# A change to a kernel

A Trainium2 kernel in raw Bass for eight cores. Each change is traced through the code before it is run; then its result is given, and at the end why.

## The inputs

From the reference program:

~~~python
kernel_name = 'mk_adj_resnorm_d1_adj_r2_861bd2'
_drawn_inputs = setup_inputs
def setup_inputs(seed: int=0):
    np.random.seed(seed)
    _w = jnp.asarray
    def _rec_inputs():
        import jax
        import jax.numpy as jnp
        _gk = jax.random.key(seed)
        x = -0.0001538 + 1 * jax.random.normal(jax.random.fold_in(_gk, 1), (64, 128, 384), jnp.float32)
        _a = jax.random.bernoulli(jax.random.fold_in(_gk, 2), 0.015625, (64, 128, 128))
        _a = jnp.logical_or(_a, jnp.swapaxes(_a, -1, -2))
        _a = jnp.logical_or(_a, jnp.eye(128, dtype=bool))
        _af = _a.astype(jnp.float32)
        _af = _af * jax.random.uniform(jax.random.fold_in(_gk, 3), (64, 128, 128), jnp.float32, 0.05, 4.42607)
        adj = _af
        return (x, adj)
    x, adj = _rec_inputs()
    def _L0_gnn_setup():
        import jax, jax.numpy as jnp
        import numpy as np
        NUM_HEADS = 12
        HIDDEN = 384
        HEAD = HIDDEN // NUM_HEADS
        B, N = (16, 256)
        key = jax.random.key(seed)
        ks = jax.random.split(key, 9)
        s = 0.02
        return {'x': jax.random.normal(ks[0], (B, N, HIDDEN), jnp.float32), 'spatial_encoding': jax.random.normal(ks[1], (B, N, N), jnp.float32), 'edge_encoding': jax.random.normal(ks[2], (B, N, N), jnp.float32), 'Wq': jax.random.normal(ks[3], (HIDDEN, HIDDEN), jnp.float32) * s, 'Wk': jax.random.normal(ks[4], (HIDDEN, HIDDEN), jnp.float32) * s, 'Wv': jax.random.normal(ks[5], (HIDDEN, HIDDEN), jnp.float32) * s, 'bv': jax.random.normal(ks[6], (HIDDEN,), jnp.float32) * s, 'Wo': jax.random.normal(ks[7], (HIDDEN, HIDDEN), jnp.float32) * s, 'bo': jax.random.normal(ks[8], (HIDDEN,), jnp.float32) * s}
    _L0_gnn_all = _L0_gnn_setup()
    _L0_gnn_in = {k: v for k, v in _L0_gnn_all.items() if k in ('Wq', 'Wk', 'Wv', 'bv', 'Wo', 'bo')}
    del _L0_gnn_all
    return {'x': x, 'adj': adj, 'L0_gnn_Wq': _L0_gnn_in['Wq'], 'L0_gnn_Wk': _L0_gnn_in['Wk'], 'L0_gnn_Wv': _L0_gnn_in['Wv'], 'L0_gnn_bv': _L0_gnn_in['bv'], 'L0_gnn_Wo': _L0_gnn_in['Wo'], 'L0_gnn_bo': _L0_gnn_in['bo']}
def setup_inputs(seed=0):
    import zlib
    import numpy as np
    out = dict(_drawn_inputs(seed))
    spreads = {}
    factors = {'L0_gnn_Wq': 8.0, 'L0_gnn_Wk': 8.0, 'L0_gnn_bv': 6.292, 'L0_gnn_bo': 2.988}
    for name, (base, spread) in spreads.items():
        noise = np.random.default_rng([zlib.crc32(name.encode()), seed]).standard_normal(out[name].shape)
        drawn = base * np.exp(spread * noise) if base else spread * noise
        out[name] = jnp.asarray(drawn.astype(out[name].dtype))
    for name, factor in factors.items():
        out[name] = (out[name] * factor).astype(out[name].dtype)
    return out
~~~

## The kernel

This version passes the check below. Parts that the changes do not touch are left out, as marked.

~~~python
from contextlib import ExitStack
import numpy as np
import concourse.bass as bass
import concourse.bacc as bacc
from concourse import mybir
from concourse.bass_utils import run_bass_kernel_spmd
FP32 = mybir.dt.float32
FP32R = mybir.dt.float32r
ALU = mybir.AluOpType
ACT = mybir.ActivationFunctionType
AX = mybir.AxisListType
CORES = 8
HEADS = 12
P = 128
# ... lines 15 to 24 stand in the diff
    TOK = QUAD * N
    QUADS = GRAPHS // QUAD
    RG = P // D
    CELLS = GRAPHS * CK
    BURSTS = CELLS // BURST
    SLOTS = BURST * RG
    HALF_SCALE = 0.5 * float(C) ** -0.5
    EPS = 1e-5
# ... lines 33 to 44 stand in the diff
            return ctx.enter_context(nc.sbuf_tensor(name, shape, dt))
        def ps(name):
            return ctx.enter_context(nc.psum_tensor(name, [P, 512], FP32))
        def sem(name):
            return ctx.enter_context(nc.semaphore(name))
        ident = sb("ident", [P, P])
# ... lines 51 to 54 left out
        w_hi = sb("w_hi", [P, 4, CK, C], FP32R)
        w_lo = sb("w_lo", [P, 4, CK, C], FP32R)
        x1_raw = sb("x1_raw", [P, CK, TOK])
        xT_hi = sb("xT_hi", [P, QUADS, CK, TOK], FP32R)
        xT_lo = sb("xT_lo", [P, QUADS, CK, TOK], FP32R)
# ... lines 60 to 64 left out
        neg_scores = [sb(f"neg_scores{n}", [P, SLOTS, N]) for n in range(2)]
        probs = sb("probs", [P, PROBS, RG, N])
        probsT = sb("probsT", [P, PROBS_T, RG, N])
        neg_max = [sb(f"neg_max{n}", [P, SLOTS]) for n in range(2)]
        folded = sb("folded", [P, (N // 2 + 2 * (N // 4)) * SLOTS])
        score_sum = sb("score_sum", [P, SLOTS])
# ... lines 71 to 77 stand in the diff
        bn = [sb(f"bn{n}", [P, 6]) for n in range(2)]
# ... lines 79 to 92 stand in the diff
        ps_scores = [ps(f"ps_scores{n}") for n in range(RG)]
        ps_probsT = ps("ps_probsT")
# ... lines 95 to 101 stand in the diff
        adj_loaded, xb_loaded = ([sem(f"{name}_loaded{Q}") for Q in range(QUADS)] for name in ("adj", "xb"))
        x1_loaded = sem("x1_loaded")
        stored = [sem(f"stored{n}") for n in range(Z)]
        zeros_set, consts_set = sem("zeros_set"), sem("consts_set")
# ... lines 106 to 111 stand in the diff
        k_ready, k_done = sem("k_ready"), sem("k_done")
        v_ready, v_done = sem("v_ready"), sem("v_done")
        scores_ready, biased, probs_done = sem("scores_ready"), sem("biased"), sem("probs_done")
        p_turned, pT_done, pv_done = sem("p_turned"), sem("pT_done"), sem("pv_done")
        halved, quartered = sem("halved"), sem("quartered")
        sum_done, nonzero_done = sem("sum_done"), sem("nonzero_done")
        recip_done, weight_done = sem("recip_done"), sem("weight_done")
        weight_turned, weightT_done = sem("weight_turned"), sem("weightT_done")
        o_done, o_high, o_split, last_split = sem("o_done"), sem("o_high"), sem("o_split"), sem("last_split")
# ... lines 121 to 127 stand in the diff
        def bank_left(stage):
            if stage[0] in ("v", "turn", "out"):
                return {"v": v_done, "turn": weightT_done, "out": z_done}[stage[0]], stage[1] + 1
            return (q_done if stage[0] == "q" else k_done), qk_count(*stage[1:])
        def bank_of(stage):
# ... lines 133 to 142 stand in the diff
            if b <= CK:
                return x[:, b // CK, b % CK, :]
            width = HALF * N if b < LAST else N
            return x[:, 1, 1:CK, (b - CK - 1) * HALF * N:(b - CK - 1) * HALF * N + width]
        def as_weighted(o, b):
# ... lines 148 to 155 stand in the diff
                graphs = slice(Q * QUAD, (Q + 1) * QUAD)
                sp.dma_start(adj_sb[:, graphs, :], adj[:, graphs, :]).then_inc(adj_loaded[Q], DMA)
            def load_xb(Q):
# ... lines 159 to 171 stand in the diff
            sp.dma_start(wo_raw, w_o).then_inc(wo_loaded, DMA)
            load_adj(1)
            sp.dma_start(bo_row[:, :], bo.to_broadcast([P, C])).then_inc(bo_loaded, DMA)
# ... lines 175 to 181 left out
        def _(pool):
            def add_bo(G):
                if G == 0:
                    pool.wait_ge(bo_loaded, DMA)
                if G % QUAD == 0:
                    pool.wait_ge(xb_loaded[G // QUAD], DMA)
                pool.tensor_tensor(xb[:, G, :], xb[:, G, :], bo_row[:, :], ALU.add).then_inc(xb_done, 1)
            def fold_scores(b):
                for part in range(2):
                    heads = slice(part * HALF * RG, (part + 1) * HALF * RG)
                    folds = 2 * b + part + 1
                    pool.wait_ge(biased, HALF * folds)
                    if b:
                        pool.wait_ge(quartered, folds - 2)
                    pool.tensor_tensor(half[:, heads], neg_scores[b % 2][:, heads, 0:N // 2],
                                       neg_scores[b % 2][:, heads, N // 2:N], ALU.add).then_inc(halved, 1)
                    pool.wait_ge(halved, folds)
# ... lines 199 to 207 left out
            def low_heads(b):
                pool.wait_ge(o_high, b + 1)
                pool.tensor_tensor(weighted_heads(xT_lo, b), as_weighted(oT[:, :], b),
                                   weighted_heads(xT_hi, b).bitcast(FP32), ALU.subtract).then_inc(o_split, 1)
            def normalise(G):
                n = G % 2
                pool.wait_ge(stats_done, G + 1)
# ... lines 215 to 228 stand in the diff
            pool.affine_select(out=ident[:, :], in_=ident[:, :], compare_op=ALU.not_equal, fill=1.0, base=0,
# ... lines 230 to 235 stand in the diff
            fold_scores(0)
            split_x1()
            fold_scores(1)
            low_heads(0)
            pool.wait_ge(wo_high, 1)
# ... lines 241 to 263 left out
        def _(pe):
            def warm_up(times):
                for _ in range(times):
                    pe.matmul(ps_scores[0][:, 0:N], zeros[:, :], zeros[:, :], start=True, stop=True)
            def three_pass(dst, lhs_hi, lhs_lo, rhs_hi, rhs_lo, before=None):
                for c in range(CK):
# ... lines 270 to 273 left out
                    mm = pe.matmul(dst, lhs_hi(c), rhs_lo(c), start=False, stop=(c == CK - 1))
                return mm
            def take_bank(stage):
                n = stages.index(stage)
# ... lines 278 to 314 stand in the diff
            def project_q(Q, t):
                project_q_or_k("q", Q, t)
            def project_k(Q, t):
                project_q_or_k("k", Q, t)
            def project_v(G):
                bank, Q = take_bank(("v", G)), G // QUAD
                pe.wait_ge(wv_split, 1)
                if Q:
                    pe.wait_ge(x1_split, CK)
# ... lines 324 to 340 stand in the diff
                    pe.wait_ge(consts_set, 3)
                else:
                    pe.wait_ge(pT_done, s)
                for j in range(RG):
                    mm = pe.transpose(ps_probsT[:, j * N:(j + 1) * N], probs[:, s % PROBS, j, :], ident[:, :])
                mm.then_inc(p_turned, 1)
            def probs_times_v(bank, s):
                G, t = cells[s]
                i = s % BURST
                for j in range(RG):
                    mm = pe.matmul(bank[j * D:(j + 1) * D, i * N:(i + 1) * N],
# ... lines 352 to 354 left out
            def burst_times_v(b):
                pe.wait_ge(v_done, QUAD if b < CK else GRAPHS)
                pe.wait_ge(pT_done, BURST * (b + 1))
                if b:
                    pe.wait_ge(o_done, b)
# ... lines 360 to 370 stand in the diff
                for i in range(BURST):
                    mm = turn_cell_weights(bank, i)
                mm.then_inc(weight_turned, 1)
            def turn_last_weights(part):
                pe.wait_ge(weight_done, LAST + part + 1)
                for i in range(HALF * part, HALF * (part + 1)):
                    mm = turn_cell_weights(ps_scores[part], i)
# ... lines 378 to 385 left out
            def project_out(G):
                bank, Q = take_bank(("out", G)), G // QUAD
                def before(c):
# ... lines 389 to 392 left out
                    elif G < QUAD + HALF:
                        pe.wait_ge(o_split, LAST)
                    else:
                        pe.wait_ge(last_split, G - GRAPHS + 3)
                if G == 0:
                    pe.wait_ge(wo_split, 1)
# ... lines 399 to 472 stand in the diff
        def _(act):
# ... lines 474 to 486 stand in the diff
                    .then_inc(q_done, 1)
            def exponentials(s):
                b, i = divmod(s, BURST)
                n = b % 2
                act.wait_ge(biased, s + 1)
                if s >= PROBS:
                    act.wait_ge(p_turned, s - PROBS + 1)
                if i == 0 and b >= 2:
                    act.wait_ge(recip_done, b - 1)
                for j in range(RG):
                    h = i * RG + j
                    ex = act.activation(probs[:, s % PROBS, j, :], neg_scores[n][:, h, :], ACT.Exp,
                                        bias=neg_max[n][:, h:h + 1], scale=-1.0,
                                        accum_out=prob_sum[n][:, h:h + 1])
                ex.then_inc(probs_done, 1)
            def copy_probs(s):
                act.wait_ge(p_turned, s + 1)
                if s >= PROBS_T:
                    act.wait_ge(pv_done, s - PROBS_T + 1)
                act.activation(probsT[:, s % PROBS_T, :, :].rearrange("p j n -> p (j n)"), ps_probsT[:, :],
                               ACT.Copy).then_inc(pT_done, 1)
# ... lines 508 to 574 stand in the diff
            copy_probs(15)
            exponentials(17)
# ... lines 577 to 612 stand in the diff
                dve.tensor_copy(k_sb[:, Q, t, :], bank_of(("k", Q, t))[:, :]).then_inc(k_done, 1)
            def keep_v(G):
                if G == 0:
                    dve.wait_ge(bv_loaded, DMA)
                dve.wait_ge(v_ready, G + 1)
                dve.tensor_tensor(v_sb[:, G, :], bank_of(("v", G))[:, 0:C], bv_row[:, :], ALU.add)\
                    .then_inc(v_done, 1)
            def add_bias(s):
                b, i = divmod(s, BURST)
                n, G = b % 2, cells[s][0]
                if i == 0:
                    if b in (0, CK):
                        dve.wait_ge(adj_loaded[b // CK], DMA)
# ... lines 626 to 632 stand in the diff
                                                  adj_sb[:, G, :], -2.0, NEG_INIT, ALU.add, ALU.min,
                                                  neg_max[n][:, h:h + 1])
                op.then_inc(biased, 1)
            def find_zero_rows(b):
                n = b % 2
                dve.wait_ge(quartered, 2 * (b + 1))
                dve.tensor_reduce(score_sum[:, :], quarter[n], AX.X, ALU.add).then_inc(sum_done, 1)
                dve.wait_ge(sum_done, b + 1)
                dve.tensor_tensor(nonzero[n][:, :], neg_max[n][:, :], score_sum[:, :], ALU.logical_or)\
                    .then_inc(nonzero_done, 1)
            def head_weights(b, part=0):
                n = b % 2
                heads = slice(part * HALF * RG, (part + 1) * HALF * RG) if b == LAST else slice(0, SLOTS)
                done = b + part + 1
                dve.wait_ge(probs_done, BURST * b + HALF * (part + 1) if b == LAST else BURST * (b + 1))
                dve.reciprocal(recip[:, heads], prob_sum[n][:, heads]).then_inc(recip_done, 1)
                dve.wait_ge(recip_done, done)
# ... lines 650 to 657 stand in the diff
                if b:
                    dve.wait_ge(o_split, b)
                dve.tensor_tensor(oT[:, :], ps_o[:, :], weightT[:, :], ALU.mult).then_inc(o_done, 1)
                dve.tensor_tensor(weighted_heads(xT_hi, b), as_weighted(ps_o[:, :], b), as_weighted(weightT[:, :], b),
                                  ALU.mult).then_inc(o_high, 1)
            def weigh_last(part):
                columns = slice(part * HALF * N, (part + 1) * HALF * N)
                bank = ps_o if part == 0 else ps_scores[2]
# ... lines 666 to 676 left out
            def residual(G):
                dve.wait_ge(y_ready, G + 1)
                dve.wait_ge(xb_done, G + 1)
                if G >= Z:
                    dve.wait_ge(stored[G % Z], DMA * (G // Z))
                dve.tensor_tensor(z_sb[:, G % Z, :], bank_of(("out", G))[:, 0:C], xb[:, G, :], ALU.add)\
                    .then_inc(z_done, 1)
            def statistics(G):
                n = G % 2
                dve.wait_ge(z_done, G + 1)
# ... lines 687 to 693 stand in the diff
                dve.wait_ge(rstd_done, G + 1)
                dve.tensor_scalar(z_sb[:, G % Z, :], z_sb[:, G % Z, :], mean_var[n][:, 0:1], rstd[n][:, 0:1],
                                  ALU.subtract, ALU.mult).then_inc(last_normed, 1)
# ... lines 697 to 779 stand in the diff
    out = nc.dram_tensor("out", out_shape, FP32, kind="ExternalOutput").ap()
    graph_attention_layernorm(nc, *args, out)
def kernel(x, adj, L0_gnn_Wq, L0_gnn_Wk, L0_gnn_Wv, L0_gnn_bv, L0_gnn_Wo, L0_gnn_bo):
    x, adj = np.asarray(x), np.asarray(adj)
    graphs, n, c = x.shape
    per, ck = graphs // CORES, c // P
# ... lines 786 to 793 stand in the diff
    maps = []
    for core in range(CORES):
        xc, ac = x[core * per:(core + 1) * per], adj[core * per:(core + 1) * per]
        own = {
            "x_turned": xc.reshape(per // QUAD, QUAD * n, c).transpose(0, 2, 1).reshape(per // QUAD, ck, P, QUAD * n),
# ... lines 799 to 805 left out
~~~

## The check

Each version is built for the chip and then run in the instruction-level simulator with its race detector on. The run must end, and the outputs must be finite and agree with the reference within bounds. A version can fail by a data race, a semaphore race, a deadlock, NaN or inf, wrong values, a read of memory that it has not written, or a refusal by the build. The simulator fills memory that was never written with NaN and refuses most reads of bytes that still belong to an earlier tile.

## Change 1, to the kernel above

~~~diff
--- before.py
+++ after.py
@@ -15,10 +15,10 @@
 QUAD = 4
 DMA = 16
 BURST = 4
-FIRST_WARM, SECOND_WARM = 10, 4
+WARM = 10
 PROBS, PROBS_T = 3, 8
 Z = 4
-def graph_attention_layernorm(nc, x_turned, x_rows, adj, w_first, w_third, w_v, w_o, bv, bo, out):
+def graph_attention_layernorm(nc, x_turned, x_rows, adj, w_qk, w_third, w_v, w_o, bv, bo, out):
     GRAPHS, N, C = out.shape
     D = C // HEADS
     CK = C // P
@@ -33,12 +33,13 @@
     NEG_INIT = 3.0e38
     LAST = BURSTS - 1
     HALF = BURST // 2
+    ACT_FIRST = 3
     cells = [(g, t) for t in range(CK) for g in range(QUAD)] + [(QUAD + g, 0) for g in range(QUAD)]
     cells += [(4, 1), (5, 1), (4, 2), (5, 2), (6, 1), (6, 2), (7, 1), (7, 2)]
     stages = [("q", 0, 1), ("k", 0, 1), ("q", 0, 2), ("k", 0, 2),
-              ("v", 0), ("v", 1), ("v", 2), ("v", 3), ("turn", 0), ("q", 1, 0), ("k", 1, 0), ("q", 1, 1), ("k", 1, 1),
-              ("turn", 1), ("q", 1, 2), ("k", 1, 2), ("v", 4), ("turn", 2), ("v", 5), ("v", 6), ("v", 7),
-              ("out", 0), ("turn", 3), ("out", 1), ("out", 2), ("turn", 4), ("out", 3), ("out", 4), ("out", 5),
+              ("v", 0), ("v", 1), ("v", 2), ("v", 3), ("turn", 0), ("q", 1, 0), ("k", 1, 0), ("q", 1, 1), ("turn", 1),
+              ("k", 1, 1), ("q", 1, 2), ("k", 1, 2), ("turn", 2), ("v", 4), ("v", 5), ("v", 6), ("v", 7),
+              ("turn", 3), ("out", 0), ("out", 1), ("turn", 4), ("out", 2), ("out", 3), ("out", 4), ("out", 5),
               ("out", 6), ("out", 7)]
     with ExitStack() as ctx:
         def sb(name, shape, dt=FP32):
@@ -71,7 +72,7 @@
         nonzero = [sb(f"nonzero{n}", [P, SLOTS]) for n in range(2)]
         prob_sum = [sb(f"prob_sum{n}", [P, SLOTS]) for n in range(2)]
         recip = sb("recip", [P, SLOTS])
-        weight = sb("weight", [P, SLOTS])
+        weight_rows = sb("weight_rows", [P, BURST * P])
         weightT = sb("weightT", [P, BURST * N])
         oT = sb("oT", [P, BURST * N])
         z_sb = sb("z", [P, Z, C])
@@ -79,14 +80,14 @@
         mean_var = [sb(f"mean_var{n}", [P, 2]) for n in range(2)]
         var_eps = [sb(f"var_eps{n}", [P, 1]) for n in range(2)]
         rstd = [sb(f"rstd{n}", [P, 1]) for n in range(2)]
-        shift = sb("shift", [P, 1])
+        shift = [sb(f"shift{n}", [P, 1]) for n in range(2)]
         def flat(t):
             return t[:, :, :].rearrange("p a b -> p (a b)")
         half = folded[:, 0:SLOTS * N // 2].rearrange("p (h k) -> p h k", h=SLOTS)
         quarter = [folded[:, SLOTS * (2 + n) * N // 4:SLOTS * (3 + n) * N // 4].rearrange("p (h k) -> p h k", h=SLOTS)
                    for n in range(2)]
         x0_raw = flat(neg_scores[0])[:, 0:CK * TOK].rearrange("p (c n) -> p c n", c=CK)
-        w_first_raw = flat(neg_scores[1])[:, 0:CK * 4 * P].rearrange("p (c n m) -> p c n m", c=CK, n=2)
+        w_qk_raw = flat(neg_scores[1])[:, 0:2 * CK * 2 * P].rearrange("p (t c n m) -> p t c n m", t=2, c=CK, n=2)
         w_third_raw = folded[:, 0:2 * CK * P].rearrange("p (n c m) -> p n c m", n=2, c=CK)
         wo_raw = z_sb[:, 0:CK, :]
         wv_raw = probsT[:, 4:, :, :].rearrange("p a b c -> p (a b c)")[:, 0:CK * C].rearrange("p (c m) -> p c m", c=CK)
@@ -95,7 +96,7 @@
         ps_proj = [ps(f"ps_proj{n}") for n in range(2)]
         ps_o = ps("ps_o")
         x0_loaded = [sem(f"x0_loaded{c}") for c in range(CK)]
-        w_first_loaded = [sem(f"w_first_loaded{c}") for c in range(CK)]
+        w_loaded = [[sem(f"w_loaded{t}_{c}") for c in range(CK)] for t in range(2)]
         w_third_loaded = sem("w_third_loaded")
         wv_loaded, wo_loaded = sem("wv_loaded"), sem("wo_loaded")
         bv_loaded, bo_loaded = sem("bv_loaded"), sem("bo_loaded")
@@ -106,6 +107,7 @@
         x_high, x_split = sem("x_high"), sem("x_split")
         x1_high, x1_split = sem("x1_high"), sem("x1_split")
         w_high, w_split = sem("w_high"), sem("w_split")
+        w_third_hi, w_third_split = sem("w_third_hi"), sem("w_third_split")
         wv_high, wv_split = sem("wv_high"), sem("wv_split")
         wo_high, wo_split = sem("wo_high"), sem("wo_split")
         q_ready, q_done = sem("q_ready"), sem("q_done")
@@ -121,7 +123,7 @@
         y_ready, xb_done, z_done = sem("y_ready"), sem("xb_done"), sem("z_done")
         bn_done, stats_done = sem("bn_done"), sem("stats_done")
         eps_done, rstd_done, shift_done = sem("eps_done"), sem("rstd_done"), sem("shift_done")
-        normed, last_normed = sem("normed"), sem("last_normed")
+        normed, act_normed, last_normed = sem("normed"), sem("act_normed"), sem("last_normed")
         block = ctx.enter_context(nc.Block())
         def qk_count(Q, t):
             return CK * Q + t + 1
@@ -133,10 +135,14 @@
             if stage in (("q", 0, 0), ("k", 0, 0)):
                 return ps_o if stage[0] == "q" else ps_probsT
             return ps_proj[stages.index(stage) % 2]
-        def first_columns(w, c):
-            return w[:, 0:2, c, 0:2 * P]
+        def chunk_columns(w, t, c):
+            return w[:, 0:2, c, t * P:(t + 1) * P]
         def third_columns(w):
             return w[:, 0:2, :, 2 * P:C]
+        def normalised(G):
+            if G < ACT_FIRST:
+                return normed, G + 1
+            return (act_normed, G - ACT_FIRST + 1) if G < GRAPHS - 1 else (last_normed, 1)
         def tokens(G):
             return slice(G % QUAD * N, (G % QUAD + 1) * N)
         def weighted_heads(x, b):
@@ -148,8 +154,8 @@
             return o if b <= CK else o.rearrange("p (t m) -> p t m", t=HALF)
         @block.sync
         def _(sp):
-            def load_first(c):
-                sp.dma_start(w_first_raw[:, c], w_first[c]).then_inc(w_first_loaded[c], DMA)
+            def load_w(t, c):
+                sp.dma_start(w_qk_raw[:, t, c], w_qk[t, c]).then_inc(w_loaded[t][c], DMA)
             def load_x0(c):
                 sp.dma_start(x0_raw[:, c, :], x_turned[0][c]).then_inc(x0_loaded[c], DMA)
             def load_adj(Q):
@@ -159,13 +165,15 @@
                 graphs = slice(Q * QUAD, (Q + 1) * QUAD)
                 sp.dma_start(xb[:, graphs, :], x_rows[:, graphs, :]).then_inc(xb_loaded[Q], DMA)
             def store(G):
-                sp.wait_ge(*(normed, G + 1) if G < GRAPHS - 2 else (last_normed, G - GRAPHS + 3))
+                sp.wait_ge(*normalised(G))
                 sp.dma_start(out[G], z_sb[:, G % Z, :]).then_inc(stored[G % Z], DMA)
             for c in range(CK):
                 load_x0(c)
-                load_first(c)
+                load_w(0, c)
+            for c in range(CK):
+                load_w(1, c)
+            load_adj(0)
             sp.dma_start(w_third_raw, w_third).then_inc(w_third_loaded, DMA)
-            load_adj(0)
             sp.dma_start(wv_raw, w_v).then_inc(wv_loaded, DMA)
             sp.dma_start(bv_row[:, :], bv.to_broadcast([P, C])).then_inc(bv_loaded, DMA)
             sp.dma_start(x1_raw[:, :, :], x_turned[1].rearrange("c p n -> p c n")).then_inc(x1_loaded, DMA)
@@ -215,14 +223,18 @@
                 pool.tensor_scalar(var_eps[n][:, :], mean_var[n][:, 1:2], 1.0, EPS, ALU.mult, ALU.add)\
                     .then_inc(eps_done, 1)
                 pool.wait_ge(eps_done, G + 1)
+                if G >= ACT_FIRST + 2:
+                    pool.wait_ge(act_normed, G - ACT_FIRST - 1)
                 pool.tensor_tensor(rstd[n][:, :], var_eps[n][:, :], minus_half[:, :], ALU.pow).then_inc(rstd_done, 1)
-                if G >= GRAPHS - 2:
+                if G == GRAPHS - 1:
                     return
                 pool.wait_ge(rstd_done, G + 1)
-                pool.tensor_scalar(shift[:, :], mean_var[n][:, 0:1], -1.0, rstd[n][:, 0:1], ALU.mult, ALU.mult)\
+                pool.tensor_scalar(shift[n][:, :], mean_var[n][:, 0:1], -1.0, rstd[n][:, 0:1], ALU.mult, ALU.mult)\
                     .then_inc(shift_done, 1)
+                if G >= ACT_FIRST:
+                    return
                 pool.wait_ge(shift_done, G + 1)
-                pool.tensor_scalar(z_sb[:, G % Z, :], z_sb[:, G % Z, :], rstd[n][:, 0:1], shift[:, 0:1],
+                pool.tensor_scalar(z_sb[:, G % Z, :], z_sb[:, G % Z, :], rstd[n][:, 0:1], shift[n][:, 0:1],
                                    ALU.mult, ALU.add).then_inc(normed, 1)
             pool.memset(ident[:, :], 0.0).then_inc(consts_set, 1)
             pool.wait_ge(consts_set, 1)
@@ -230,6 +242,11 @@
                                pattern=[[-1, P]], channel_multiplier=1).then_inc(consts_set, 1)
             pool.memset(minus_half[:, :], -0.5).then_inc(consts_set, 1)
             pool.wait_ge(consts_set, 3)
+            pool.wait_ge(w_third_hi, 1)
+            pool.tensor_tensor(third_columns(w_lo).rearrange("p n c m -> p (n c) m"),
+                               w_third_raw.rearrange("p n c m -> p (n c) m"),
+                               third_columns(w_hi).bitcast(FP32).rearrange("p n c m -> p (n c) m"),
+                               ALU.subtract).then_inc(w_third_split, 1)
             pool.wait_ge(wv_high, 1)
             pool.tensor_tensor(w_lo[:, 2, :, :], wv_raw, w_hi[:, 2, :, :].bitcast(FP32), ALU.subtract)\
                 .then_inc(wv_split, 1)
@@ -278,37 +295,28 @@
                 if n >= 2:
                     pe.wait_ge(*bank_left(stages[n - 2]))
                 return bank_of(stage)
-            def project_first():
-                outs = [("q", 0, 0), ("k", 0, 0), ("q", 0, 1), ("k", 0, 1)]
-                def part(stage, c, w, x, start, stop):
-                    n, col = (0 if stage[0] == "q" else 1), slice(stage[2] * P, (stage[2] + 1) * P)
-                    return pe.matmul(bank_of(stage)[:, :], w[:, n, c, col], x[:, 0, c, :], start=start, stop=stop)
-                for c in range(CK - 1):
-                    pe.wait_ge(x_high, c + 1)
-                    pe.wait_ge(w_high, c + 1)
-                    for stage in outs:
-                        part(stage, c, w_hi, xT_hi, c == 0, False)
-                    pe.wait_ge(x_split, c + 1)
-                    for stage in outs:
-                        part(stage, c, w_hi, xT_lo, False, False)
-                    pe.wait_ge(w_split, c + 1)
-                    for stage in outs:
-                        part(stage, c, w_lo, xT_hi, False, False)
-                    if c == 0:
-                        warm_up(SECOND_WARM)
-                pe.wait_ge(x_high, CK)
-                pe.wait_ge(w_high, CK)
-                for stage in outs:
-                    part(stage, CK - 1, w_hi, xT_hi, False, False)
-                    pe.wait_ge(x_split, CK)
-                    part(stage, CK - 1, w_hi, xT_lo, False, False)
-                    pe.wait_ge(w_split, CK)
-                    part(stage, CK - 1, w_lo, xT_hi, False, True).then_inc(q_ready if stage[0] == "q" else k_ready, 1)
+            def project_first(t, c):
+                def part(kind, w, x, start, stop):
+                    return pe.matmul(bank_of((kind, 0, t))[:, :], w[:, 0 if kind == "q" else 1, c, t * P:(t + 1) * P],
+                                     x[:, 0, c, :], start=start, stop=stop)
+                pe.wait_ge(x_high, c + 1)
+                pe.wait_ge(w_high, CK * t + c + 1)
+                part("q", w_hi, xT_hi, c == 0, False)
+                part("k", w_hi, xT_hi, c == 0, False)
+                pe.wait_ge(x_split, c + 1)
+                part("q", w_hi, xT_lo, False, False)
+                part("k", w_hi, xT_lo, False, False)
+                pe.wait_ge(w_split, CK * t + c + 1)
+                q = part("q", w_lo, xT_hi, False, c == CK - 1)
+                k = part("k", w_lo, xT_hi, False, c == CK - 1)
+                if c == CK - 1:
+                    q.then_inc(q_ready, 1)
+                    k.then_inc(k_ready, 1)
             def project_q_or_k(kind, Q, t):
                 bank = take_bank((kind, Q, t))
                 ready = q_ready if kind == "q" else k_ready
                 w, col = (0 if kind == "q" else 1), slice(t * P, (t + 1) * P)
-                pe.wait_ge(w_split, CK + 1 if t == CK - 1 else CK)
+                pe.wait_ge(*(w_third_split, 1) if t == CK - 1 else (w_split, CK * (t + 1)))
                 three_pass(bank[:, :], lambda c: w_hi[:, w, c, col], lambda c: w_lo[:, w, c, col],
                            lambda c: xT_hi[:, Q, c, :], lambda c: xT_lo[:, Q, c, :],
                            lambda c: pe.wait_ge(x1_split if Q else x_split, c + 1)).then_inc(ready, 1)
@@ -324,17 +332,17 @@
                 three_pass(bank[:, 0:C], lambda c: xT_hi[:, Q, c, tokens(G)], lambda c: xT_lo[:, Q, c, tokens(G)],
                            lambda c: w_hi[:, 2, c, :], lambda c: w_lo[:, 2, c, :]).then_inc(v_ready, 1)
             def scores(b):
-                if b:
-                    pe.wait_ge(biased, BURST * b)
                 for i, (G, t) in enumerate(cells[BURST * b:BURST * (b + 1)]):
                     pe.wait_ge(q_done, qk_count(G // QUAD, t))
                     pe.wait_ge(k_done, qk_count(G // QUAD, t))
+                    if b:
+                        pe.wait_ge(biased, BURST * (b - 1) + i + 1)
                     for j in range(RG):
                         d = slice(j * D, (j + 1) * D)
                         mm = pe.matmul(ps_scores[j][:, i * N:(i + 1) * N], q_sb[d, G // QUAD, t, tokens(G)],
                                        k_sb[d, G // QUAD, t, tokens(G)], start=True, stop=True,
                                        tile_position=(j * D, 0))
-                mm.then_inc(scores_ready, 1)
+                    mm.then_inc(scores_ready, 1)
             def turn_probs(s):
                 pe.wait_ge(probs_done, s + 1)
                 if s == 0:
@@ -360,11 +368,7 @@
                 for s in range(BURST * b, BURST * (b + 1)):
                     probs_times_v(ps_o, s)
             def turn_cell_weights(bank, i):
-                for j in range(RG):
-                    head = weight[:, i * RG + j:i * RG + j + 1].to_broadcast([P, D])
-                    mm = pe.matmul(bank[j * D:(j + 1) * D, i * N:(i + 1) * N], head, ident[:, :], start=True, stop=True,
-                                   tile_position=(0, j * D))
-                return mm
+                return pe.transpose(bank[:, i * N:(i + 1) * N], weight_rows[:, i * P:(i + 1) * P], ident[:, :])
             def turn_weights(b):
                 bank = take_bank(("turn", b))
                 pe.wait_ge(weight_done, b + 1)
@@ -399,74 +403,79 @@
                 three_pass(bank[:, 0:C], lambda c: xT_hi[:, Q, c, tokens(G)], lambda c: xT_lo[:, Q, c, tokens(G)],
                            lambda c: w_hi[:, 3, c, :], lambda c: w_lo[:, 3, c, :], before).then_inc(y_ready, 1)
             pe.wait_ge(zeros_set, 1)
-            warm_up(FIRST_WARM)
-            project_first()
+            warm_up(WARM)
+            project_first(0, 0)
+            project_first(0, 1)
+            project_first(0, 2)
+            project_first(1, 0)
             scores(0)
-            project_q(0, 2)
-            project_k(0, 2)
+            project_first(1, 1)
+            project_first(1, 2)
             turn_probs(0)
             scores(1)
+            turn_probs(1)
+            project_q(0, 2)
+            turn_probs(2)
+            project_k(0, 2)
+            turn_probs(3)
             project_v(0)
-            turn_probs(1)
+            turn_probs(4)
             project_v(1)
-            turn_probs(2)
+            scores(2)
+            turn_probs(5)
             project_v(2)
-            turn_probs(3)
+            turn_probs(6)
             project_v(3)
-            turn_probs(4)
-            turn_probs(5)
             turn_weights(0)
             burst_times_v(0)
-            scores(2)
+            turn_probs(7)
             project_q(1, 0)
-            turn_probs(6)
+            turn_probs(8)
             project_k(1, 0)
-            turn_probs(7)
+            turn_probs(9)
             project_q(1, 1)
-            turn_probs(8)
-            scores(3)
-            project_k(1, 1)
-            turn_probs(9)
             turn_weights(1)
             burst_times_v(1)
+            scores(3)
+            turn_probs(10)
+            project_k(1, 1)
+            turn_probs(11)
             project_q(1, 2)
-            turn_probs(10)
+            turn_probs(12)
             project_k(1, 2)
-            turn_probs(11)
-            project_v(4)
-            turn_probs(12)
-            scores(4)
-            turn_probs(13)
             turn_weights(2)
             burst_times_v(2)
+            turn_probs(13)
+            project_v(4)
+            scores(4)
+            turn_probs(14)
             project_v(5)
-            turn_probs(14)
+            turn_probs(15)
             project_v(6)
-            turn_probs(15)
+            turn_probs(16)
             project_v(7)
-            turn_probs(16)
-            scores(5)
             turn_probs(17)
-            project_out(0)
-            turn_probs(18)
             turn_weights(3)
             burst_times_v(3)
+            scores(5)
+            turn_probs(18)
+            project_out(0)
             turn_probs(19)
             project_out(1)
+            turn_weights(4)
+            burst_times_v(4)
             turn_probs(20)
             project_out(2)
             turn_probs(21)
-            turn_weights(4)
-            burst_times_v(4)
-            turn_probs(22)
             project_out(3)
             turn_last_weights(0)
             last_times_v(0)
+            turn_probs(22)
+            project_out(4)
             turn_probs(23)
-            project_out(4)
+            project_out(5)
             turn_last_weights(1)
             last_times_v(1)
-            project_out(5)
             project_out(6)
             project_out(7)
         @block.scalar
@@ -474,13 +483,13 @@
             def x0_high(c):
                 act.wait_ge(x0_loaded[c], DMA)
                 act.activation(xT_hi[:, 0, c, :], x0_raw[:, c, :], ACT.Copy).then_inc(x_high, 1)
-            def w_first_high(c):
-                act.wait_ge(w_first_loaded[c], DMA)
-                act.activation(first_columns(w_hi, c), w_first_raw[:, c], ACT.Copy).then_inc(w_high, 1)
+            def w_high_part(t, c):
+                act.wait_ge(w_loaded[t][c], DMA)
+                act.activation(chunk_columns(w_hi, t, c), w_qk_raw[:, t, c], ACT.Copy).then_inc(w_high, 1)
             def w_third_high():
                 act.wait_ge(w_third_loaded, DMA)
                 act.activation(third_columns(w_hi).rearrange("p n c m -> p (n c) m"),
-                               w_third_raw.rearrange("p n c m -> p (n c) m"), ACT.Copy).then_inc(w_high, 1)
+                               w_third_raw.rearrange("p n c m -> p (n c) m"), ACT.Copy).then_inc(w_third_hi, 1)
             def keep_q(Q, t):
                 act.wait_ge(q_ready, qk_count(Q, t))
                 act.activation(q_sb[:, Q, t, :], bank_of(("q", Q, t))[:, :], ACT.Copy, scale=HALF_SCALE)\
@@ -508,67 +517,78 @@
             def copy_weights(b):
                 act.wait_ge(weight_turned, b + 1)
                 if b:
-                    act.wait_ge(o_done, b)
+                    act.wait_ge(o_high, b)
                 act.activation(weightT[:, :], bank_of(("turn", b))[:, :], ACT.Copy).then_inc(weightT_done, 1)
             def copy_last_weights(part):
                 columns = slice(part * HALF * N, (part + 1) * HALF * N)
                 act.wait_ge(weight_turned, LAST + part + 1)
                 if part == 0:
-                    act.wait_ge(o_done, LAST)
+                    act.wait_ge(o_high, LAST)
                 act.activation(weightT[:, columns], ps_scores[part][:, columns], ACT.Copy).then_inc(weightT_done, 1)
             def x1_high_part(c):
                 if c == 0:
                     act.wait_ge(x1_loaded, DMA)
                 act.activation(xT_hi[:, 1, c, :], x1_raw[:, c, :], ACT.Copy).then_inc(x1_high, 1)
+            def wv_high_parts():
+                act.wait_ge(wv_loaded, DMA)
+                act.activation(w_hi[:, 2, :, :], wv_raw, ACT.Copy).then_inc(wv_high, 1)
+            def wo_high_parts():
+                act.wait_ge(wo_loaded, DMA)
+                act.activation(w_hi[:, 3, :, :], wo_raw, ACT.Copy).then_inc(wo_high, 1)
+            def normalise(G):
+                n = G % 2
+                act.wait_ge(shift_done, G + 1)
+                act.activation(z_sb[:, G % Z, :], z_sb[:, G % Z, :], ACT.Identity, bias=shift[n][:, 0:1],
+                               scale=rstd[n][:, 0:1]).then_inc(act_normed, 1)
             for c in range(CK):
                 x0_high(c)
-                w_first_high(c)
+                w_high_part(0, c)
+            for c in range(CK):
+                w_high_part(1, c)
+            keep_q(0, 0)
+            exponentials(0)
             w_third_high()
-            keep_q(0, 0)
             keep_q(0, 1)
-            act.wait_ge(wv_loaded, DMA)
-            act.activation(w_hi[:, 2, :, :], wv_raw, ACT.Copy).then_inc(wv_high, 1)
-            exponentials(0)
             exponentials(1)
-            keep_q(0, 2)
             copy_probs(0)
             exponentials(2)
             copy_probs(1)
-            x1_high_part(0)
+            wv_high_parts()
             exponentials(3)
             copy_probs(2)
-            x1_high_part(1)
+            keep_q(0, 2)
             exponentials(4)
             copy_probs(3)
-            x1_high_part(2)
+            x1_high_part(0)
             exponentials(5)
             copy_probs(4)
-            act.wait_ge(wo_loaded, DMA)
-            act.activation(w_hi[:, 3, :, :], wo_raw, ACT.Copy).then_inc(wo_high, 1)
+            x1_high_part(1)
             exponentials(6)
             copy_probs(5)
+            x1_high_part(2)
+            exponentials(7)
+            copy_probs(6)
             copy_weights(0)
-            exponentials(7)
-            keep_q(1, 0)
-            copy_probs(6)
             exponentials(8)
             copy_probs(7)
             exponentials(9)
-            keep_q(1, 1)
             copy_probs(8)
+            keep_q(1, 0)
             exponentials(10)
             copy_probs(9)
+            wo_high_parts()
+            exponentials(11)
+            keep_q(1, 1)
             copy_weights(1)
-            exponentials(11)
-            keep_q(1, 2)
             copy_probs(10)
             exponentials(12)
             copy_probs(11)
             exponentials(13)
+            keep_q(1, 2)
             copy_probs(12)
             exponentials(14)
+            copy_weights(2)
             copy_probs(13)
-            copy_weights(2)
             exponentials(15)
             copy_probs(14)
             exponentials(16)
@@ -577,36 +597,32 @@
             copy_probs(16)
             exponentials(18)
             copy_probs(17)
+            copy_weights(3)
             exponentials(19)
             copy_probs(18)
-            copy_weights(3)
             exponentials(20)
             copy_probs(19)
             exponentials(21)
+            copy_weights(4)
             copy_probs(20)
             exponentials(22)
             copy_probs(21)
-            copy_weights(4)
             exponentials(23)
+            copy_last_weights(0)
             copy_probs(22)
-            copy_last_weights(0)
             copy_probs(23)
             copy_last_weights(1)
+            for G in range(ACT_FIRST, GRAPHS - 1):
+                normalise(G)
         @block.vector
         def _(dve):
             def x0_low(c):
                 dve.wait_ge(x_high, c + 1)
                 dve.tensor_tensor(xT_lo[:, 0, c, :], x0_raw[:, c, :], xT_hi[:, 0, c, :].bitcast(FP32),
                                   ALU.subtract).then_inc(x_split, 1)
-            def w_first_low(c):
-                dve.wait_ge(w_high, c + 1)
-                dve.tensor_tensor(first_columns(w_lo, c), w_first_raw[:, c], first_columns(w_hi, c).bitcast(FP32),
-                                  ALU.subtract).then_inc(w_split, 1)
-            def w_third_low():
-                dve.wait_ge(w_high, CK + 1)
-                dve.tensor_tensor(third_columns(w_lo).rearrange("p n c m -> p (n c) m"),
-                                  w_third_raw.rearrange("p n c m -> p (n c) m"),
-                                  third_columns(w_hi).bitcast(FP32).rearrange("p n c m -> p (n c) m"),
+            def w_low(t, c):
+                dve.wait_ge(w_high, CK * t + c + 1)
+                dve.tensor_tensor(chunk_columns(w_lo, t, c), w_qk_raw[:, t, c], chunk_columns(w_hi, t, c).bitcast(FP32),
                                   ALU.subtract).then_inc(w_split, 1)
             def keep_k(Q, t):
                 dve.wait_ge(k_ready, qk_count(Q, t))
@@ -626,7 +642,7 @@
                     if b >= 2:
                         dve.wait_ge(probs_done, BURST * (b - 1))
                         dve.wait_ge(halved, 2 * (b - 1))
-                    dve.wait_ge(scores_ready, b + 1)
+                dve.wait_ge(scores_ready, s + 1)
                 for j in range(RG):
                     h = i * RG + j
                     op = dve.tensor_tensor_reduce(neg_scores[n][:, h, :], ps_scores[j][:, i * N:(i + 1) * N],
@@ -650,8 +666,11 @@
                 dve.wait_ge(nonzero_done, b + 1)
                 if b and part == 0:
                     dve.wait_ge(weight_turned, b)
-                dve.tensor_tensor(weight[:, heads], nonzero[n][:, heads], recip[:, heads], ALU.mult)\
-                    .then_inc(weight_done, 1)
+                def spread(x):
+                    wide = x[:, heads].rearrange("p (h a) -> p h a", a=1)
+                    return wide.to_broadcast([P, heads.stop - heads.start, D])
+                dve.tensor_tensor(weight_rows[:, :].rearrange("p (h d) -> p h d", d=D)[:, heads, :],
+                                  spread(nonzero[n]), spread(recip), ALU.mult).then_inc(weight_done, 1)
             def weigh_heads(b):
                 dve.wait_ge(weightT_done, b + 1)
                 dve.wait_ge(pv_done, BURST * (b + 1))
@@ -687,7 +706,7 @@
                 dve.bn_stats(bn[n][:, :], z_sb[:, G % Z, :]).then_inc(bn_done, 1)
                 dve.wait_ge(bn_done, G + 1)
                 if G >= 2:
-                    dve.wait_ge(normed, G - 1)
+                    dve.wait_ge(shift_done, G - 1)
                 dve.bn_aggr(mean_var[n][:, :], bn[n][:, :]).then_inc(stats_done, 1)
             def normalise(G):
                 n = G % 2
@@ -697,83 +716,83 @@
             dve.memset(zeros[:, :], 0.0).then_inc(zeros_set, 1)
             for c in range(CK):
                 x0_low(c)
-                w_first_low(c)
-            w_third_low()
+                w_low(0, c)
+            for c in range(CK):
+                w_low(1, c)
             keep_k(0, 0)
-            keep_k(0, 1)
             add_bias(0)
             add_bias(1)
             add_bias(2)
             add_bias(3)
-            keep_k(0, 2)
+            keep_k(0, 1)
             add_bias(4)
             add_bias(5)
-            keep_v(0)
             add_bias(6)
             add_bias(7)
+            find_zero_rows(0)
+            keep_k(0, 2)
+            head_weights(0)
+            keep_v(0)
             keep_v(1)
-            find_zero_rows(0)
-            keep_v(2)
-            head_weights(0)
-            keep_v(3)
-            weigh_heads(0)
             add_bias(8)
             add_bias(9)
             add_bias(10)
             add_bias(11)
+            keep_v(2)
+            find_zero_rows(1)
+            keep_v(3)
+            weigh_heads(0)
+            head_weights(1)
             keep_k(1, 0)
-            find_zero_rows(1)
-            head_weights(1)
+            find_zero_rows(2)
+            weigh_heads(1)
             add_bias(12)
             add_bias(13)
-            keep_k(1, 1)
             add_bias(14)
             add_bias(15)
-            weigh_heads(1)
-            find_zero_rows(2)
+            keep_k(1, 1)
+            head_weights(2)
+            find_zero_rows(3)
             keep_k(1, 2)
-            head_weights(2)
+            weigh_heads(2)
             keep_v(4)
             add_bias(16)
             add_bias(17)
             add_bias(18)
-            weigh_heads(2)
             add_bias(19)
             keep_v(5)
-            find_zero_rows(3)
+            head_weights(3)
             keep_v(6)
+            find_zero_rows(4)
             keep_v(7)
-            head_weights(3)
+            weigh_heads(3)
             add_bias(20)
             add_bias(21)
-            residual(0)
             add_bias(22)
             add_bias(23)
+            residual(0)
+            head_weights(4)
             statistics(0)
-            find_zero_rows(4)
-            weigh_heads(3)
+            find_zero_rows(5)
             residual(1)
             statistics(1)
-            head_weights(4)
+            weigh_heads(4)
             residual(2)
             statistics(2)
-            find_zero_rows(5)
-            weigh_heads(4)
             head_weights(5, 0)
             residual(3)
             statistics(3)
             weigh_last(0)
             head_weights(5, 1)
             residual(4)
+            statistics(4)
             weigh_last(1)
-            statistics(4)
             residual(5)
             statistics(5)
             residual(6)
             statistics(6)
             residual(7)
             statistics(7)
-            normalise(6)
             normalise(7)
 def build_program(nc, shapes, out_shape):
     args = [nc.dram_tensor(name, shape, FP32, kind="ExternalInput").ap() for name, shape in shapes]
@@ -786,8 +805,9 @@
     def rows_by_chunk(w):
         return np.asarray(w).T.reshape(ck, P, c).transpose(1, 0, 2)
     w_qk = np.stack([np.asarray(w).T.reshape(ck, P, c) for w in (L0_gnn_Wq, L0_gnn_Wk)], axis=2)
+    w_chunks = w_qk.reshape(ck, P, 2, ck, P).transpose(3, 0, 1, 2, 4)
     shared = {
-        "w_first": w_qk[..., 0:2 * P], "w_third": w_qk[..., 2 * P:].transpose(1, 2, 0, 3),
+        "w_qk": w_chunks[0:2], "w_third": w_chunks[2].transpose(1, 2, 0, 3),
         "w_v": rows_by_chunk(L0_gnn_Wv), "w_o": rows_by_chunk(L0_gnn_Wo),
         "bv": np.asarray(L0_gnn_bv).reshape(1, c), "bo": np.asarray(L0_gnn_bo).reshape(1, c),
     }
~~~

### Trace

1. The hunks, in order.
 - Constants: `WARM`; `w_first` becomes `w_qk`; `ACT_FIRST = 3`; new `stages` order, which moves projection banks.
 - `weight` becomes `weight_rows` [P, 512]; `shift` is doubled; `w_qk_raw` lies over `neg_scores[1]`.
 - Semaphores: `w_loaded[t][c]`, `w_third_hi`, `w_third_split`, `act_normed`.
 - SP: loads per (t, c); `store` waits on `normalised(G)`.
 - Pool: takes the third-chunk split; `normalise` stops early for G >= 3.
 - PE: `project_first(t, c)`; `scores` hands over per cell; weights turned by transpose; new order.
 - ACT: `w_high_part`, `normalise(G)` for G = 3..6, `o_high` waits, new order.
 - DVE: `w_low`; `add_bias` waits `scores_ready, s + 1`; broadcast weights; `statistics` waits `shift_done`; new order.
 - Host: `w_chunks`.

2. Weight layout. `w_qk` on the host is (c, P, 2, t, P); `transpose(3, 0, 1, 2, 4)` gives (t, c, P, 2, P), so `w_qk[t, c]` is [P, 2, P], matching `w_qk_raw[:, t, c]` and `chunk_columns`. The third chunk becomes (P, 2, c, P), as `w_third_raw` has it. `w_qk_raw` needs 1536 of the 2048 columns of `neg_scores[1]`.

3. Can `add_bias(4)` overwrite `w_qk_raw` too soon? It waits for `scores_ready` 5. `scores(1)` needs `q_done` 2, hence `project_first(1, 2)`, hence `pe.wait_ge(w_split, CK * t + c + 1)` = 6. Every split, and the ACT copy before it, is over. Closed.

4. `w_third_raw` covers `folded[0:768]`, and `half` is written there by Pool. The Pool split follows `pool.wait_ge(w_third_hi, 1)`, and `fold_scores(0)` comes later on Pool. Both are elementwise on the same partitions; the Trainium skill's GPSIMD page says each Q7 core starts the next instruction after finishing its own share, so the overwrite stays behind the read. `wv_raw` lies in `probsT` slots 4 to 6; `copy_probs(4)` follows `turn_probs(4)`, which PE issues after `project_v(0)` and its `wv_split` wait. That closes too.

5. `project_first` counts. `w_high` runs 1..3 for t=0 and 4..6 for t=1, in ACT order; `w_split` likewise on DVE. q and k groups open together lie in different banks (`ps_o`/`ps_probsT`, then `ps_proj[0]`/`[1]`). At index 2, `q(0,2)` waits for `q_done` 2. The counts fit.

6. `weight_rows`: 16 heads times 32 columns is 512. Transposing 128 columns puts head j, lane d on partition 32j + d, the old layout. The rewrite at burst b waits for `weight_turned` b. The broadcast inputs are [P, heads, 32] with a zero step, and the transpose is fp32 into an fp32 bank. No mismatch.

7. `ps_o` is read twice in `weigh_heads`, while `burst_times_v(b)` visibly waits for `o_done` and not for `o_high`. PE first runs `turn_weights(b)`, which waits for `weight_done` b + 1; DVE issues `head_weights(b)` after `weigh_heads(b - 1)` for b = 1..5 in the new order. DVE is strict FIFO, and its flush holds the next operation's start, so the second read is behind. `copy_weights` now waits for `o_high`, protecting the second read of `weightT`.

8. The tail. `rstd[n]` at G=5 waits for `act_normed` 1 (graph 3); G=6 for 2; G=7 for 3 (graph 5). `mean_var` reuse waits for `shift_done` G - 1, covering graph G - 2. `store(3)` waits for `act_normed` 1, and `residual(7)` for `stored[3]`. ACT normalises 3 after `copy_last_weights(1)`, which needs PE only as far as `project_out(5)` and `turn_last_weights(1)`; neither needs `residual(7)`. No cycle there.

9. A deadlock in the middle? `find_zero_rows(2)` now precedes `weigh_heads(1)` on DVE and needs `quartered` 6. Pool first needs `wo_high`: ACT gives it after `copy_probs(9)`, and PE's `turn_probs(9)` precedes `turn_weights(1)`, so that is reachable. Whether Pool runs `fold_scores(2)` before `low_heads(1)` stands in the left-out Pool lines; the visible start has `fold_scores(1)` before `low_heads(0)`. The bank waits: `k(1,1)` at 13 on `q(1,1)`, `turn 2` at 16 on `q(1,2)`, `v4` at 17 on `k(1,2)`, `out 1` at 23 on `weightT_done` 4, `turn 4` at 24 on `z_done` 1. Each is released by an earlier ACT or DVE item. No cycle is found in printed lines.

10. The `scores` handover. The old form waited for `biased, BURST * b` before writing any cell, incremented once after all four cells, and DVE waited for `scores_ready, b + 1`. PE and DVE therefore never held a score bank together. Now `mm.then_inc(scores_ready, 1)` stands inside the cell loop.

11. First trip: b=0, i=0. PE writes columns 0:128 of `ps_scores[0..3]`, and `scores_ready` becomes 1. DVE passes `dve.wait_ge(scores_ready, s + 1)` and runs `add_bias(0)`, reading `ps_scores[j][:, 0:128]`, j = 0..3. PE has no `biased` wait for b=0 and goes on to i=1, writing `ps_scores[j][:, 128:256]`. Are the two ordered? For cell 1 PE waits only for `q_done` and `k_done`, already met. Nothing orders the DVE read of cell 0 against the PE write of cell 1.

12. Do they overlap in the unit that matters? The columns are disjoint, so the bytes are safe. But `[P, 512]` FP32 is 2048 bytes, one bank; both accesses span all 128 partitions, so every quadrant is shared. The Trainium skill's PSUM page says a TensorE write beside a VectorE read in one bank and quadrant raises PSUM_COLLISION even at disjoint columns, and asks for ordering by bank rather than by address.

13. Middle trip: b=2, i=0. PE waits for `biased, BURST * (b - 1) + i + 1` = 5, then writes cell 8 in columns 0:128. DVE may be in `add_bias(5)`, reading columns 128:256 of the same banks. Last trip: b=5, i=0 waits for 17 while `add_bias(17)` may read. Every burst has the pair.

14. Other bank users: `turn_last_weights` writes `ps_scores[0]` and `[1]` after `weight_done` 6 and 7, behind all `add_bias` reads; the last product goes to `ps_scores[2]`. `turn_probs` waits for `pT_done`. Those stay whole-bank ordered, so only the score banks lose it.

15. Weighed up: values, counts, aliases and visible waits hold. The one fault is the per-cell handover, which leaves PE writes and DVE reads unordered in one PSUM bank from the first burst on. The remaining uncertainty is whether the race check judges PSUM by bank or by bytes; by bytes this version would go through. The forecast is a data race in the form of a PSUM bank conflict, first between the write of cell 1 and `add_bias(0)`.

Verdict before the run: it fails with a data race (chance of passing: 34 in 100).

### Result

The version failed with a data race.

~~~text
PsumBankConflict: PSUM bank conflict (core 0): DVE READ(ps_scores0) and the earlier PE WRITE(ps_scores0) both use PSUM bank 0, partitions 0-31, and nothing orders them: the earlier instruction is PE instruction #47 and engine DVE is only synchronized with PE instructions through #38.
Prior Instruction I-327 :  PE Matmult wait:S[k_done]>=1 out=[dt.float32@ps_scores0_set+384:[[512, 128], [1, 128]]] in=[dt.float32@k_sb_set+384:[[3072, 32], [1, 128]], dt.float32@q_sb_set+384:[[3072, 32], [1, 128]]] start_tensor_calc=True stop_tensor_calc=True tile_size=(32, 128) tile_position=(0, 0) 
Current Instruction I-1396 : DVE TENSOR_TENSOR_REDUCE_ADD_MIN wait:S[scores_ready]>=1 out=[dt.float32@neg_scores0_set:[[2048, 128], [1, 128]], dt.float32@neg_max0_set:[[16, 128], [1, 1]]] in=[dt.float32@ps_scores0_set:[[512, 128], [1, 128]], dt.float32@adj_sb_set:[[1024, 128], [1, 128]], 300000000000000000000000000000000000000, -2] isa_opcode=174 verify=True op_name=TENSOR_TENSOR_REDUCE_ADD_MIN rd1_en=True subdim=0 shape=CustomDveShape.TTSS imm2=0.0 row=1 perf_max=0 stateful=False 
~~~

## Trying a fix

Steps 10 to 13 found it. The write in PE instruction #47, at `ps_scores0` offset 384, is cell 3. The DVE read at offset 0, released by `scores_ready` >= 1, is `add_bias(0)` and is synchronized with PE only through #38. Whole-burst handovers in both directions are needed.

~~~diff
--- before.py
+++ after.py
@@ -333,9 +333,9 @@
                            lambda c: w_hi[:, 2, c, :], lambda c: w_lo[:, 2, c, :]).then_inc(v_ready, 1)
             def scores(b):
+                if b:
+                    pe.wait_ge(biased, BURST * b)
                 for i, (G, t) in enumerate(cells[BURST * b:BURST * (b + 1)]):
                     pe.wait_ge(q_done, qk_count(G // QUAD, t))
                     pe.wait_ge(k_done, qk_count(G // QUAD, t))
-                    if b:
-                        pe.wait_ge(biased, BURST * (b - 1) + i + 1)
                     for j in range(RG):
                         d = slice(j * D, (j + 1) * D)
@@ -343,5 +343,5 @@
                                        k_sb[d, G // QUAD, t, tokens(G)], start=True, stop=True,
                                        tile_position=(j * D, 0))
-                    mm.then_inc(scores_ready, 1)
+                mm.then_inc(scores_ready, 1)
             def turn_probs(s):
                 pe.wait_ge(probs_done, s + 1)
@@ -643,5 +643,5 @@
                         dve.wait_ge(probs_done, BURST * (b - 1))
                         dve.wait_ge(halved, 2 * (b - 1))
-                dve.wait_ge(scores_ready, s + 1)
+                    dve.wait_ge(scores_ready, b + 1)
                 for j in range(RG):
                     h = i * RG + j
~~~

PE now writes a burst only after all earlier bias reads, and DVE reads only after all four cells are written, so the score banks never have two users. The counts are 6 for `scores_ready` and 24 for `biased`. Each burst's `add_bias` calls are contiguous, so the coarser waits add no visible cycle. The remaining risk is a fault hidden behind the first, notably the Pool order around `fold_scores(2)`, which rests on left-out lines. Chance of passing: 85 in 100.

The patched version failed with a data race.

~~~text
RaceCondition: Single-core race (core 0)
WRITE(folded) without proper synchronization with prior op READ(folded) which is Pool instruction #9, but this WRITE is only synchronized with Pool instructions through #8.
Prior Instruction I-101 :  PL TensorTensor wait:S[w_third_hi]>=1 out=[dt.float32r@w_lo_set+256:[[4608, 128], [384, 6], [1, 128]]] in=[dt.float32@folded_set:[[2048, 128], [1, 768]], dt.float32@w_hi_set+256:[[4608, 128], [384, 6], [1, 128]]] op=AluOpType.subtract  update:S[w_third_split]++1
Current Instruction I-105 :  PL TensorTensor wait:S[biased]>=2 out=[dt.float32@folded_set:[[2048, 128], [1, 512]]] in=[dt.float32@neg_scores0_set:[[2048, 128], [128, 8], [1, 64]], dt.float32@neg_scores0_set+64:[[2048, 128], [128, 8], [1, 64]]] op=AluOpType.add  update:S[halved]++1
~~~

### A second try, on top of the first

The first cause held: the bank conflict is gone, and a fault that it hid now shows. I-101, Pool instruction #9, is the third-chunk split; it reads `folded` columns 0:768 through `w_third_raw`. I-105 is the first half-fold of `fold_scores(0)`, which writes `half`, columns 0:512. Its `biased` >= 2 wait leaves it synchronized with Pool only through #8. The change moved the split from DVE to Pool, and step 4 trusted issue order plus core-by-core work; the check asks for a completed read. The split already increments `w_third_split`, which only PE waits for. A Pool wait for 1 before `fold_scores(0)` supplies the missing order, and covers the second half-fold too. The `wv_raw` alias needs none: PE waits for `wv_split` in `project_v(0)`, before the `turn_probs(4)` that releases `copy_probs(4)`.

~~~diff
--- before.py
+++ after.py
@@ -251,4 +251,5 @@
             pool.tensor_tensor(w_lo[:, 2, :, :], wv_raw, w_hi[:, 2, :, :].bitcast(FP32), ALU.subtract)\
                 .then_inc(wv_split, 1)
+            pool.wait_ge(w_third_split, 1)
             fold_scores(0)
             split_x1()
~~~

Only the split increments `w_third_split`, once, and it is issued earlier on Pool, so the wait ends and closes no cycle. Both half-folds then follow the finished read of `folded`. The other reused buffers (`recip`, `nonzero`, `score_sum`, `rstd`, `shift`) have intervening waits that reach the last readers. What remains is the left-out Pool order, `weigh_last`, and any further race that the detector had not yet reached. Chance of passing: 84 in 100.

The patched version passed the check.

The pass confirms both repairs together; the `w_third_split` wait was not run without the first patch, and the patched version was not run on a chip. The patch cures the faults that the check reported. It gives up the per-cell score handover, a part of the change: `add_bias` no longer starts on cell 0 while PE writes cells 1 to 3. The printed lines show no other place to mend.

## Why change 1 failed

Between two engines PSUM is ordered by bank and quadrant, not by address: the first message and the PSUM page named in step 12 give the rule. Before the change, one increment after the last cell and PE's `biased, BURST * b` wait kept PE and DVE apart.

A chip is exposed too: that page measured TensorE writes against VectorE reads at disjoint columns raising PSUM_COLLISION, with wrong data mostly read. No chip run of this kernel is shown.

The second rule: in this check, issue order on Pool does not order a write after an earlier Pool read; a wait that follows from the read's completion, or an explicit drain, must stand between them. Before the change DVE did the third-chunk split ahead of `add_bias(0)`, so Pool's `biased` wait also covered that read of `folded`.

The trace in hindsight. The forecast was right on the first fault. Steps 10 to 12 decided it. Step 15 is off on the pair: "first between the write of cell 1 and `add_bias(0)`"; the message names cell 3, though cell 1 is equally unordered. The result settles step 15's doubt: the checker judges by bank.

Step 15 also calls the handover "The one fault". Step 4 closed the `folded` overwrite by per-core order, and the run after the first patch refused exactly that pair. Whether a chip would meet this second fault no run shows. The work of step 4 is elementwise on the same partitions, so each core reads its share before it writes there, and the second patch may do no more than satisfy the check.

Step 7 leaned on "flush holds the next operation's start", while the Trainium skill's VectorE page says an operation that is not held starts earlier. The patched version passes with that order unchanged, so the check accepts it, but that does not prove the step's reason. Step 9 rested partly on left-out Pool lines; the pass shows no deadlock there.

Step 13 names pairs that the other waits exclude. Before `scores(2)` PE passes the bank wait of `project_v(1)`, `k_done` 3, and DVE issues `keep_k(0, 2)` only after `add_bias(7)`. Before `scores(5)` PE passes `turn_probs(17)`, whose `probs_done` 18 needs `biased` 18, so `add_bias(17)` is over. The pair that every burst does have is the one of step 11: a later cell's write against the read of an earlier cell of the same burst.

To carry over. When a handover from TensorE to VectorE is made finer than a PSUM bank, check that the producer's later writes to that bank, where they share a quadrant with the consumer's read, are ordered against it, even at disjoint columns. When work moves to another engine, check again each buffer reuse that the old engine's semaphore covered.
